# A change to a kernel

A Trainium2 kernel in raw Bass. Each change is traced through the code before it is run; then its result is given, and at the end why.

## The reference

~~~python
import numpy as np
import jax
import jax.numpy as jnp
def _softmax(x, axis=-1):
    return jax.nn.softmax(x, axis=axis)
def _gelu(x):
    return jax.nn.gelu(x, approximate=True)
def _silu(x):
    return jax.nn.silu(x)
def _sigmoid(x):
    return jax.nn.sigmoid(x)
def _layernorm(x, axis=-1, eps=1e-05):
    m = jnp.mean(x, axis=axis, keepdims=True)
    v = jnp.var(x, axis=axis, keepdims=True)
    return (x - m) / jnp.sqrt(v + eps)
def _scatter_add(tgt, idx, src, axis=0):
    return tgt.at[idx].add(src)
def _segment_sum(src, seg, n):
    return jax.ops.segment_sum(src, seg, n)
kernel_name = 'mk_early_fusion_d1_tok_img768_r4_cf69c9'
def setup_inputs(seed: int=0):
    np.random.seed(seed)
    _w = jnp.asarray
    def _rec_inputs():
        import jax
        import jax.numpy as jnp
        _rk = jax.random.key(seed)
        x = -0.000356955 + 1 * jax.random.normal(jax.random.fold_in(_rk, 1), (128, 3, 224, 224), jnp.float32)
        txt = -0.000642543 + 1.41352 * jax.random.normal(jax.random.fold_in(_rk, 2), (128, 77, 192), jnp.float32)
        return (x, txt)
    x, txt = _rec_inputs()
    def _L0_tok_setup():
        import jax, jax.numpy as jnp
        import numpy as np
        P = 16
        IMG = 224
        C = 3
        HID = 192
        NP = (IMG // P) ** 2
        PATCH_DIM = C * P * P
        def _extract_patches(images):
            B, c, H, Wd = images.shape
            x = images.reshape(B, c, H // P, P, Wd // P, P)
            x = x.transpose(0, 2, 4, 1, 3, 5)
            return x.reshape(B, H // P * (Wd // P), c * P * P)
        key = jax.random.key(seed)
        k1, k2, k3, k4 = jax.random.split(key, 4)
        images = jax.random.normal(k1, (128, C, IMG, IMG), dtype=jnp.float32)
        W = jax.random.normal(k2, (HID, PATCH_DIM), dtype=jnp.float32) * PATCH_DIM ** (-0.5)
        b = jax.random.normal(k3, (HID,), dtype=jnp.float32) * 0.01
        pos = jax.random.normal(k4, (1, NP, HID), dtype=jnp.float32)
        return {'images': images, 'W': W, 'b': b, 'pos': pos}
    _L0_tok_all = _L0_tok_setup()
    _L0_tok_in = {k: v for k, v in _L0_tok_all.items() if k in ('W', 'b', 'pos')}
    del _L0_tok_all
    def _L0_attn_setup():
        import jax, jax.numpy as jnp
        import numpy as np
        import math
        EMBED_DIM = 192
        NUM_HEADS = 12
        N_QUBITS = 96
        D_K = N_QUBITS // NUM_HEADS
        key = jax.random.key(seed)
        k1, k2, k3 = jax.random.split(key, 3)
        x = jax.random.normal(k1, (8, 256, EMBED_DIM), dtype=jnp.float32)
        theta = jax.random.uniform(k2, (N_QUBITS,), dtype=jnp.float32, minval=-math.pi, maxval=math.pi)
        W_combine = jax.random.normal(k3, (EMBED_DIM, N_QUBITS), dtype=jnp.float32) / math.sqrt(N_QUBITS)
        return {'x': x, 'theta': theta, 'W_combine': W_combine}
    _L0_attn_all = _L0_attn_setup()
    _L0_attn_in = {k: v for k, v in _L0_attn_all.items() if k in ('theta', 'W_combine')}
    del _L0_attn_all
    def _L0_ffn_setup():
        import jax, jax.numpy as jnp
        import numpy as np
        DIM = 192
        HIDDEN = 192
        NUM_EXPERTS = 4
        B, S = (16, 512)
        key = jax.random.key(seed)
        ks = jax.random.split(key, 7)
        sd = 1.0 / np.sqrt(DIM)
        sh = 1.0 / np.sqrt(HIDDEN)
        return {'x': jax.random.normal(ks[0], (B, S, DIM), dtype=jnp.float32), 'router_w': jax.random.uniform(ks[1], (DIM, NUM_EXPERTS), jnp.float32, -sd, sd), 'router_b': jax.random.uniform(ks[2], (NUM_EXPERTS,), jnp.float32, -sd, sd), 'w1': jax.random.uniform(ks[3], (NUM_EXPERTS, DIM, HIDDEN), jnp.float32, -sd, sd), 'b1': jax.random.uniform(ks[4], (NUM_EXPERTS, HIDDEN), jnp.float32, -sd, sd), 'w2': jax.random.uniform(ks[5], (NUM_EXPERTS, HIDDEN, DIM), jnp.float32, -sd, sd), 'b2': jax.random.uniform(ks[6], (NUM_EXPERTS, DIM), jnp.float32, -sd, sd)}
    _L0_ffn_all = _L0_ffn_setup()
    _L0_ffn_in = {k: v for k, v in _L0_ffn_all.items() if k in ('router_w', 'router_b', 'w1', 'b1', 'w2', 'b2')}
    del _L0_ffn_all
    return {'x': x, 'txt': txt, 'L0_tok_W': _L0_tok_in['W'], 'L0_tok_b': _L0_tok_in['b'], 'L0_tok_pos': _L0_tok_in['pos'], 'L0_attn_theta': _L0_attn_in['theta'], 'L0_attn_W_combine': _L0_attn_in['W_combine'], 'L0_ffn_router_w': _L0_ffn_in['router_w'], 'L0_ffn_router_b': _L0_ffn_in['router_b'], 'L0_ffn_w1': _L0_ffn_in['w1'], 'L0_ffn_b1': _L0_ffn_in['b1'], 'L0_ffn_w2': _L0_ffn_in['w2'], 'L0_ffn_b2': _L0_ffn_in['b2']}
def reference(x, txt, L0_tok_W, L0_tok_b, L0_tok_pos, L0_attn_theta, L0_attn_W_combine, L0_ffn_router_w, L0_ffn_router_b, L0_ffn_w1, L0_ffn_b1, L0_ffn_w2, L0_ffn_b2):
    import jax
    import jax.numpy as jnp
    def _L0_tok_ref(images, W, b, pos):
        import jax, jax.numpy as jnp
        import numpy as np
        P = 16
        IMG = 224
        C = 3
        HID = 192
        NP = (IMG // P) ** 2
        PATCH_DIM = C * P * P
        def _extract_patches(images):
            B, c, H, Wd = images.shape
            x = images.reshape(B, c, H // P, P, Wd // P, P)
            x = x.transpose(0, 2, 4, 1, 3, 5)
            return x.reshape(B, H // P * (Wd // P), c * P * P)
        patches = _extract_patches(images)
        emb = jnp.einsum('bnd,hd->bnh', patches, W) + b
        return emb + pos
    def _L0_attn_ref(x, theta, W_combine):
        import jax, jax.numpy as jnp
        import numpy as np
        import math
        EMBED_DIM = 192
        NUM_HEADS = 12
        N_QUBITS = 96
        D_K = N_QUBITS // NUM_HEADS
        B, S, _ = x.shape
        xs = x[..., :N_QUBITS]
        q_vecs = jnp.cos(xs) * jnp.cos(theta)
        q = q_vecs.reshape(B, S, NUM_HEADS, D_K).transpose(0, 2, 1, 3)
        scores = jnp.einsum('bhsd,bhtd->bhst', q, q) / math.sqrt(D_K)
        probs = jax.nn.softmax(scores, axis=-1)
        attn = jnp.einsum('bhst,bhtd->bhsd', probs, q)
        attn = attn.transpose(0, 2, 1, 3).reshape(B, S, N_QUBITS)
        return attn @ W_combine.T
    def _L0_ffn_ref(x, router_w, router_b, w1, b1, w2, b2):
        import jax, jax.numpy as jnp
        import numpy as np
        DIM = 192
        HIDDEN = 192
        NUM_EXPERTS = 4
        B, S = (16, 512)
        logits = jnp.einsum('bsd,de->bse', x, router_w) + router_b
        probs = jax.nn.softmax(logits, axis=-1)
        idx = jnp.argmax(probs, axis=-1)
        dispatch = jax.nn.one_hot(idx, NUM_EXPERTS, dtype=x.dtype)
        h = jnp.einsum('bsd,edh->besh', x, w1) + b1[None, :, None, :]
        h = jax.nn.gelu(h, approximate=False)
        y = jnp.einsum('besh,ehd->besd', h, w2) + b2[None, :, None, :]
        out = jnp.einsum('besd,bse->bsd', y, dispatch)
        out = out + x
        return out
    h = _L0_tok_ref(x, L0_tok_W, L0_tok_b, L0_tok_pos)
    h = jnp.concatenate([h, txt], axis=1)
    h = h + _L0_attn_ref(_layernorm(h, axis=-1), L0_attn_theta, L0_attn_W_combine)
    h = h + _L0_ffn_ref(_layernorm(h, axis=-1), L0_ffn_router_w, L0_ffn_router_b, L0_ffn_w1, L0_ffn_b1, L0_ffn_w2, L0_ffn_b2)
    return h
_drawn_inputs = setup_inputs
def setup_inputs(seed=0):
    import zlib
    import numpy as np
    out = dict(_drawn_inputs(seed))
    spreads = {}
    factors = {'L0_tok_b': 8.0, 'L0_ffn_b1': 8.0, 'L0_ffn_b2': 3.285}
    for name, (base, spread) in spreads.items():
        noise = np.random.default_rng([zlib.crc32(name.encode()), seed]).standard_normal(out[name].shape)
        drawn = base * np.exp(spread * noise) if base else spread * noise
        out[name] = jnp.asarray(drawn.astype(out[name].dtype))
    for name, factor in factors.items():
        out[name] = (out[name] * factor).astype(out[name].dtype)
    return out
~~~

## The kernel

This version passes the check below. Parts that the changes do not touch are left out, as marked.

~~~python
import numpy as np
import concourse.bass as bass
from concourse import mybir
from contextlib import ExitStack
f32 = mybir.dt.float32
f16 = mybir.dt.float16
ALU = mybir.AluOpType
ACT = mybir.ActivationFunctionType
AX = mybir.AxisListType
B = 128
SLOTS = 2
PAIRS = B // SLOTS
D = 192
TI, TX = 196, 77
T = TI + TX
TS, NT = 98, 3
TP = TS * NT
PD = 768
KP = PD // 128
NQ, NH, DK = 96, 12, 8
NG, HG = 3, 4
KC = 128
KR = T - 2 * KC
TK = 288
NE = 4
HC = NE * D // 128
# ... lines 27 to 31 left out
class At:
    def __init__(self, base, reg=None):
        self.base, self.reg = base, reg
    def n(self, per, c=0):
        v = per * self.base + c
        return v if self.reg is None else self.reg * per + v
    @property
    def first(self):
        return self.reg is None and self.base == 0
    @property
    def last(self):
        return self.reg is None and self.base == PAIRS - 1
    def next(self):
        return At(self.base + 1, self.reg)
    def prev(self):
        return At(self.base - 1, self.reg)
# ... lines 48 to 55 stand in the diff
        self.reg, self.start = reg, self.count
# ... lines 57 to 145 stand in the diff
            if name in mine:
                mine[name](i, *where)
    follow(first_steps())
    follow(pair_steps(At(0), False, True))
    turns = PAIRS - 2
    with eng.Fori(0, turns) as j:
        for t in tallies:
            t.enter(j)
        follow(pair_steps(At(1, j), True, True))
    for t in tallies:
        t.leave(turns)
    follow(pair_steps(At(PAIRS - 1), True, False))
    follow(last_steps())
def early_fusion_kernel(nc, patches, txt, w_patch, b_patch, pos, theta, w_combine, w_router,
                        b_router, w1, b1, w2, b2, out):
    ctx = ExitStack()
    with ctx:
        def sb(name, shape, dt=f32):
            return ctx.enter_context(nc.sbuf_tensor(name, shape, dt))
        def sem(name):
            return ctx.enter_context(nc.semaphore(name))
        w_patch_sb = sb("w_patch_sb", [128, KP, D])
        pos_sb = sb("pos_sb", [TS, 2, D])
        b_patch_sb = sb("b_patch_sb", [TS, D])
        cos_theta = sb("cos_theta", [TS, NQ])
        w_combine_sb = sb("w_combine_sb", [NQ, D])
# ... lines 172 to 174 left out
        w2_sb = sb("w2_sb", [128, HC, D])
        b2_sb = sb("b2_sb", [100, D])
        ident = sb("ident", [128, 128])
# ... lines 178 to 182 left out
        zero = sb("zero", [TS, 1])
        spare = sb("spare", [1, 1])
        x_sb = sb("x_sb", [128, SLOTS, KP, TI])
# ... lines 186 to 197 left out
        qa_T = sb("qa_T", [128, SLOTS, NG, TK], f16)
        qb_T = sb("qb_T", [128, SLOTS, NG, TK], f16)
        qa_rest = sb("qa_rest", [128, SLOTS, NG, 128], f16)
        q_T = sb("q_T", [NQ, SLOTS, 2 * KC + HG * 32])
# ... lines 202 to 207 left out
        attn = sb("attn", [TS, SLOTS, NT, NQ])
        attn_T = sb("attn_T", [NQ, TP])
        h1 = sb("h1", [TS, SLOTS, NT, D])
# ... lines 211 to 213 left out
        x2 = sb("x2", [TS, SLOTS, NT, D])
        resid = sb("resid", [TS, SLOTS, NT, D])
        x2_T = sb("x2_T", [100, 2, SLOTS, TP])
        logit = sb("logit", [TS, NT, NE])
        top = sb("top", [TS, NT])
        ranked = sb("ranked", [TS, NT, NE])
        best = sb("best", [TS, NT])
        onehot = sb("onehot", [TS, NT, 100])
        hidden = sb("hidden", [128, HC, SLOTS, TP])
# ... lines 223 to 231 stand in the diff
        consts_ready = sem("consts_ready")
# ... lines 233 to 255 stand in the diff
        @block.sync
        def _(sp):
            for dst, src in ((w_patch_sb[:], w_patch), (pos_sb[:], pos),
                             (b_patch_sb[:], b_patch.partition_broadcast(TS)),
                             (normed[:, 0, :], theta.partition_broadcast(TS)),
                             (w_combine_sb[:], w_combine), (w_router_sb[:], w_router),
                             (b_router_sb[:], b_router.partition_broadcast(TS)),
                             (w1_sb[0:96, 0, :], w1[0]), (w1_sb[0:96, 1, :], w1[1]),
                             (w2_sb[:], w2), (b2_sb[96:100, :], b2)):
                sp.dma_start(dst, src).then_inc(consts_loaded, 16)
            def load(i, s):
                b = i.n(SLOTS, s)
                if not i.first:
# ... lines 269 to 279 stand in the diff
            sp.wait_ge(consts_made, N_MADE)
            for e in range(NE):
                sp.dma_start(w1_sb[96 + e:97 + e, 1, e * D:(e + 1) * D], b1[e:e + 1, :]).then_inc(consts_loaded, 16)
            for s in range(SLOTS):
                load(At(0), s)
# ... lines 285 to 291 stand in the diff
        def _(pool):
            made = [0]
# ... lines 294 to 297 left out
            make(pool.memset(ident[:], 0.0))
# ... lines 299 to 318 left out
            for g in range(HG):
                for s in range(1):
                    make(pool.memset(v_rest[32 * g:32 * g + KR, :, :, 32 * g + DK:32 * g + DK + 1], 1.0))
            assert made[0] == N_MADE, made
            chain = Tally(2 * SLOTS)
            def link(ins):
                chain.add()
                ins.then_inc(pool_chain, 1)
                pool.wait_ge(pool_chain, chain.now())
# ... lines 328 to 334 stand in the diff
                link(pool.tensor_tensor(rstd[:, s, :], moments[:, :, 1], eps[:], ALU.add))
                pool.tensor_tensor(rstd[:, s, :], rstd[:, s, :], neg_half[:], ALU.pow).then_inc(done, 1)
            def rstd_1(i, s):
                inverse_deviation(rstd1, moments1, ln1_rstd, ln1_stats, i, s)
            def rstd_2(i, s):
                inverse_deviation(rstd2, moments2, ln2_rstd, ln2_stats, i, s)
            def copy_parts(i, s):
                pool.wait_ge(q_split, i.n(2, s + 1))
                pool.tensor_tensor(q_a[:, s, :, 0, :], q_b[:, s, :, 0, :],
                                   zero[:, :, None].to_broadcast([TS, NT * NH, DK]), ALU.add)
                for part in range(1, 4):
                    ins = pool.tensor_copy(q_a[:, s, :, part, :], q_b[:, s, :, part // 2, :])
                ins.then_inc(qa_ready, 1)
            def residual(i, s):
                pool.wait_ge(x2_ready, i.n(2, s + 1))
                pool.tensor_tensor(resid[:, s], h1[:, s], x2[:, s], ALU.add).then_inc(resid_ready, 1)
            run_steps(pool, {"txt": place_text, "ln1_stats": rstd_1, "ln2_stats": rstd_2,
                             "q": copy_parts, "ln2_apply": residual}, [chain])
        @block.scalar
        def _(act):
            act.wait_ge(consts_made, N_MADE)
            act.wait_ge(theta_cos, 1)
# ... lines 357 to 362 left out
            def exponential(i, s, u):
                n = s * UNITS + u
                act.wait_ge(scores_done, i.n(2 * UNITS, n + 1))
                if u == 0 and not i.first:
                    act.wait_ge(pv_done, i.n(2 * NG, NG * (s - 1)))
                group = NG * s + (u - 2) // HG
                if u >= 2 and (u - 2) % HG == 0 and not (i.first and group < 2):
                    act.wait_ge(pv_done, i.n(2 * NG, group - 1))
                src = pair_ps[n % 2]
# ... lines 372 to 375 left out
                else:
                    j, g = divmod(u - 2, HG)
                    a, b = probs[:, (NG * s + j) % 2, g], src[:, :, 0:T]
                act.activation(a, b, ACT.Exp, scale=DK ** -0.5).then_inc(exp_done, 1)
            def gelu(i, s, c):
                act.wait_ge(ffn1_done, i.n(6, 3 * s + c + 1))
                act.activation(hidden[:, 2 * c:2 * c + 2, s, 0:T], pair_ps[(3 * s + c) % 2][:, :, 0:T],
                               ACT.Gelu).then_inc(gelu_done, 1)
            run_steps(act, {"cos": cosine, "score": exponential, "ffn1": gelu}, [])
# ... lines 385 to 398 stand in the diff
                    link(dve.tensor_scalar(tmp, tmp, ROUND, -TWO_PI, ALU.subtract, ALU.mult))
                    link(dve.tensor_tensor(tmp, tmp, x, ALU.add))
                else:
                    link(dve.tensor_scalar(out, tmp, ROUND, -6.28125, ALU.subtract, ALU.mult))
                    link(dve.tensor_tensor(x, out, x, ALU.add))
                    link(dve.tensor_scalar(tmp, tmp, ROUND, 6.28125 - TWO_PI, ALU.subtract, ALU.mult))
                    link(dve.tensor_tensor(tmp, tmp, x, ALU.add))
                return dve.scalar_tensor_tensor(out, tmp, -1.0, tmp, ALU.mult, ALU.max)
            dve.wait_ge(consts_loaded, 16 * N_CONST_DMAS)
            dve.tensor_tensor(pos_sb[:], pos_sb[:], b_patch_sb[:, None, :].to_broadcast([TS, 2, D]),
                              ALU.add).then_inc(consts_ready, 1)
            reduce_angle(cos_x[:, 0, 0, :], normed[:, 0, :], turns_sb[:, 0, :], False).then_inc(theta_cos, 1)
# ... lines 411 to 421 stand in the diff
                link(ins)
                dve.memset(spare[:], 0.0)
                for t in range(NT):
# ... lines 425 to 431 stand in the diff
                dve.wait_ge(ln1_rstd, i.n(2, s + 1))
                for t in range(NT):
                    ins = dve.tensor_scalar(normed[:, t, :], h[:, s, t, 0:NQ], moments1[:, t, 0:1],
                                            rstd1[:, s, t:t + 1], ALU.subtract, ALU.mult)
                link(ins)
                reduce_angle(angle[:, s], normed[:], turns_sb[:], True).then_inc(angle_ready, 1)
            def split_q(i, s):
                dve.wait_ge(cos_ready, i.n(2, s + 1))
                link(dve.tensor_tensor(q[:, s], cos_x[:, s], cos_theta[:, None, :].to_broadcast([TS, NT, NQ]), ALU.mult))
                qv = q[:, s].rearrange("p t (h d) -> p (t h) d", d=DK)
                link(dve.tensor_copy(q_b[:, s, :, 0, :], qv))
# ... lines 443 to 495 stand in the diff
                for t in range(NT):
                    ins = dve.tensor_scalar(x2[:, s, t, :], h1[:, s, t, :], moments2[:, t, 0:1],
# ... lines 498 to 527 stand in the diff
                            "combine": add_attention, "ln2_stats": moments_2, "ln2_apply": norm_2,
                            "x2T": read_x2T, "logits": choose, "hotT": read_hotT, "ffn2": finish},
                      [chain, jobs])
        @block.tensor
# ... lines 532 to 584 stand in the diff
                    pe.wait_ge(gelu_done, i.n(6, n - 1))
                dst = pair_ps[n % 2]
                if u < 2:
                    for x, j in enumerate((0, 1) if u == 0 else (2,)):
                        ins = pe.matmul(dst[:, x, 0:T], qa_rest[:, s, j, :], qb_T[:, s, j, 0:T], start=True, stop=True)
                else:
                    j, g = divmod(u - 2, HG)
                    for c in range(2):
                        ins = pe.matmul(dst[:, c, 0:T], qa_T[32 * g:32 * g + 32, s, j, KC * c:KC * c + KC],
                                        qb_T[32 * g:32 * g + 32, s, j, 0:T], start=True, stop=True)
                ins.then_inc(scores_done, 1)
# ... lines 596 to 604 stand in the diff
                    for g in range(HG):
                        ins = pe.matmul(bank4[32 * g:32 * g + DK + 1, 0:T], v[:, s, c, HG * j + g, :],
                                        probs[:, n % 2, g, c, :], start=False, stop=c == 1)
# ... lines 608 to 659 stand in the diff
                    pe.wait_ge(gelu_done, i.n(6, n - 1))
                for x in range(2):
                    m = 128 * (2 * c + x)
                    pe.matmul(pair_ps[n % 2][:, x, 0:T], w1_sb[0:96, 0, m:m + 128], x2_T[0:96, 0, s, 0:T],
                              start=True, stop=False)
# ... lines 665 to 688 stand in the diff
def kernel(x, txt, L0_tok_W, L0_tok_b, L0_tok_pos, L0_attn_theta, L0_attn_W_combine, L0_ffn_router_w,
           L0_ffn_router_b, L0_ffn_w1, L0_ffn_b1, L0_ffn_w2, L0_ffn_b2):
    import concourse.bacc as bacc
    from concourse.bass_utils import run_bass_kernel_spmd
# ... lines 693 to 717 left out
~~~

## The check

Each version is built for the chip and then run in the instruction-level simulator with its race detector on. The run must end, and the outputs must be finite and agree with the reference within bounds. A version can fail by a data race, a semaphore race, a deadlock, NaN or inf, wrong values, a read of memory that it has not written, or a refusal by the build. The simulator fills memory that was never written with NaN and refuses most reads of bytes that still belong to an earlier tile.

## Change 1, to the kernel above

~~~diff
--- before.py
+++ after.py
@@ -48,8 +48,9 @@
 class Tally:
     def __init__(self, per_loop):
         self.count, self.per_loop, self.reg, self.start = 0, per_loop, None, 0
-    def now(self):
-        return self.count if self.reg is None else self.reg * self.per_loop + self.count
+    def now(self, more=0):
+        n = self.count + more
+        return n if self.reg is None else self.reg * self.per_loop + n
     def add(self):
         self.count += 1
     def enter(self, reg):
@@ -57,89 +58,88 @@
     def leave(self, turns):
         assert self.count - self.start == self.per_loop, (self.count - self.start, self.per_loop)
         self.count, self.reg = self.start + turns * self.per_loop, None
-def attention_steps(i, s, between):
+JOBS = {"patch": 1, "qaT": 1, "qbT": 1, "qfT": 1, "vT": 1, "norm": 1, "attnT": 1, "combine": 2,
+        "x2T": 2, "logits": 1, "hotT": 1, "ffn2": 1}
+JOBS_PER_PAIR = SLOTS * (5 + NG + 1 + 2 + 2 + 1 + 1 + NT)
+BANKS = 3
+assert JOBS_PER_PAIR % BANKS == 0
+def attention_steps(i, s, after):
     for u in range(UNITS):
         yield ("score", i, s, u)
-        if u in (8, 12):
-            yield ("pv", i, s, (u - 8) // 4)
-        if u in (9, 13):
-            yield ("norm", i, s, (u - 9) // 4)
-        yield from between.get(u, [])
-def ffn2_fill(between, g, s, units):
-    for p, u in enumerate(units):
-        between.setdefault(u, []).append(("ffn2", g, s, p, len(units)))
+        yield from after.get(u, [])
 def pair_steps(i, has_prev, has_next):
-    fill = {}
-    if has_prev:
-        ffn2_fill(fill, i.prev(), 0, range(0, 13))
-    yield from attention_steps(i, 0, fill)
-    fill = {0: [("pv", i, 0, 2)], 1: [("norm", i, 0, 2)], 2: [("attnT", i, 0)],
-            3: [("combine", i, 0), ("ln2_stats", i, 0)], 4: [("ln2_apply", i, 0)],
-            5: [("x2T", i, 0)], 6: [("logits", i, 0)], 7: [("hotT", i, 0)]}
-    if has_prev:
-        ffn2_fill(fill, i.prev(), 1, range(6, 14))
-    yield from attention_steps(i, 1, fill)
-    g = i.next()
+    p, g = i.prev(), i.next()
+    def ffn2(s, t):
+        return [("ffn2", p, s, t)] if has_prev else []
+    yield from ffn2(0, 0)
+    yield from attention_steps(i, 0, {
+        2: ffn2(0, 1), 7: [("pv", i, 0, 0)], 8: ffn2(0, 2), 9: [("norm", i, 0, 0)],
+        11: [("pv", i, 0, 1)], 13: [("norm", i, 0, 1)]})
+    yield from attention_steps(i, 1, {
+        1: [("pv", i, 0, 2)], 2: ffn2(1, 0), 3: [("norm", i, 0, 2)], 5: [("attnT", i, 0)],
+        6: [("combine", i, 0), ("ln2_stats", i, 0)], 7: [("pv", i, 1, 0)],
+        8: ffn2(1, 1) + [("ln2_apply", i, 0)], 9: [("norm", i, 1, 0)],
+        10: ffn2(1, 2), 11: [("pv", i, 1, 1), ("x2T", i, 0)], 12: [("logits", i, 0)],
+        13: [("norm", i, 1, 1)]})
     yield ("pv", i, 1, 2)
+    yield ("hotT", i, 0)
     if has_next:
         yield ("txt", g, 0)
-        yield ("patch", g, 0, 0)
+        yield ("patch", g, 0)
     yield ("norm", i, 1, 2)
     if has_next:
-        yield ("patch", g, 0, 1)
         yield ("ln1_stats", g, 0)
+        yield ("txt", g, 1)
+        yield ("patch", g, 1)
     yield ("attnT", i, 1)
     if has_next:
-        yield ("patch", g, 1, 0)
         yield ("ln1_apply", g, 0)
+    yield ("ffn1", i, 0, 0)
     yield ("combine", i, 1)
     yield ("ln2_stats", i, 1)
     if has_next:
-        yield ("txt", g, 1)
-        yield ("patch", g, 1, 1)
+        yield ("cos", g, 0)
+        yield ("ln1_stats", g, 1)
     yield ("ln2_apply", i, 1)
     if has_next:
-        yield ("ln1_stats", g, 1)
-    yield ("x2T", i, 1)
-    if has_next:
         yield ("ln1_apply", g, 1)
-        yield ("cos", g, 0)
         yield ("cos", g, 1)
-    yield ("ffn1", i, 0, 0)
-    yield ("logits", i, 1)
     yield ("ffn1", i, 0, 1)
-    yield ("hotT", i, 1)
     if has_next:
         yield ("q", g, 0)
     yield ("ffn1", i, 0, 2)
-    if has_next:
+    yield ("x2T", i, 1)
+    if has_next:
+        yield ("qbT", g, 0)
+        yield ("qaT", g, 0)
+    yield ("logits", i, 1)
+    if has_next:
+        yield ("qfT", g, 0)
         yield ("q", g, 1)
-        yield ("qaT", g, 0)
-        yield ("qbT", g, 0)
+    yield ("hotT", i, 1)
+    if has_next:
+        yield ("vT", g, 0)
     yield ("ffn1", i, 1, 0)
     if has_next:
-        yield ("qfT", g, 0)
+        yield ("qbT", g, 1)
         yield ("qaT", g, 1)
-        yield ("vT", g, 0)
+        yield ("qfT", g, 1)
     yield ("ffn1", i, 1, 1)
     if has_next:
-        yield ("qbT", g, 1)
-        yield ("qfT", g, 1)
+        yield ("vT", g, 1)
     yield ("ffn1", i, 1, 2)
-    if has_next:
-        yield ("vT", g, 1)
 def first_steps():
     g = At(0)
     for s in range(SLOTS):
         yield ("txt", g, s)
-        yield ("patch", g, s, 0)
-        yield ("patch", g, s, 1)
+        yield ("patch", g, s)
         for step in ("ln1_stats", "ln1_apply", "cos", "q", "qaT", "qbT", "qfT", "vT"):
             yield (step, g, s)
 def last_steps():
     g = At(PAIRS - 1)
     for s in range(SLOTS):
-        yield ("ffn2", g, s, 0, 1)
+        for t in range(NT):
+            yield ("ffn2", g, s, t)
 def run_steps(eng, mine, tallies):
     def follow(steps):
         for name, i, *where in steps:
@@ -223,9 +223,7 @@
         o_sb = sb("o_sb", [TS, SLOTS, NT, D])
         pair_ps = [ctx.enter_context(nc.psum_tensor(f"pair_ps{n}", [128, 2, 512], f32)) for n in (0, 1)]
         bank4 = ctx.enter_context(nc.psum_tensor("bank4", [128, 512], f32))
-        wide = ctx.enter_context(nc.psum_tensor("wide", [128, 1024], f32))
-        narrow = ctx.enter_context(nc.psum_tensor("narrow", [128, 512], f32))
-        narrow16 = narrow[:, :].bitcast(f16)
+        job_banks = [ctx.enter_context(nc.psum_tensor(f"job_bank{n}", [128, 512], f32)) for n in range(BANKS)]
         consts_loaded = sem("consts_loaded")
         consts_made = sem("consts_made")
         theta_cos = sem("theta_cos")
@@ -233,23 +231,17 @@
         x_loaded = [sem(f"x_loaded{s}") for s in range(SLOTS)]
         txt_loaded = [sem(f"txt_loaded{s}") for s in range(SLOTS)]
         stored = [sem(f"stored{s}") for s in range(SLOTS)]
-        patch_done, patch_read = sem("patch_done"), sem("patch_read")
         txt_placed = sem("txt_placed")
         ln1_stats, ln1_rstd, angle_ready, cos_ready = (
             sem("ln1_stats"), sem("ln1_rstd"), sem("angle_ready"), sem("cos_ready"))
         q_split, qa_ready = sem("q_split"), sem("qa_ready")
         scores_done, exp_done = sem("scores_done"), sem("exp_done")
         pv_done, pv_read = sem("pv_done"), sem("pv_read")
-        narrow_done, narrow_read = sem("narrow_done"), sem("narrow_read")
-        combine_done, h1_ready = sem("combine_done"), sem("h1_ready")
+        job_done, job_read = sem("job_done"), sem("job_read")
         ln2_stats, ln2_rstd, x2_ready, resid_ready = (
             sem("ln2_stats"), sem("ln2_rstd"), sem("x2_ready"), sem("resid_ready"))
-        x2T_done, x2T_ready = sem("x2T_done"), sem("x2T_ready")
-        hot_ready = sem("hot_ready")
         ffn1_done, gelu_done = sem("ffn1_done"), sem("gelu_done")
-        ffn2_done, o_ready = sem("ffn2_done"), sem("o_ready")
         dve_chain, pool_chain = sem("dve_chain"), sem("pool_chain")
-        NARROW_PER_PAIR = SLOTS * (NG + 3 + 4)
         N_CONST_DMAS = 11 + NE
         N_MADE = 26
         block = ctx.enter_context(nc.Block())
@@ -269,11 +261,12 @@
                     sp.wait_ge(ln1_stats, i.n(2, s - 1))
                 sp.dma_start(x_sb[:, s], patches[b]).then_inc(x_loaded[s], 16)
                 sp.dma_start(txt_sb[0:TX, s, :], txt[b]).then_inc(txt_loaded[s], 16)
-            def store(i, s, part, parts):
-                if part != parts - 1:
+            jobs = Tally(JOBS_PER_PAIR)
+            def store(i, s, t):
+                if t != NT - 1:
                     return
                 b = i.n(SLOTS, s)
-                sp.wait_ge(o_ready, i.n(2, s + 1))
+                sp.wait_ge(job_read, jobs.now())
                 sp.dma_start(out[b, 0:TI].rearrange("(t p) d -> p t d", p=TS),
                              o_sb[:, s, 0:2, :]).then_inc(stored[s], 16)
                 sp.dma_start(out[b, TI:T], o_sb[0:TX, s, 2, :]).then_inc(stored[s], 16)
@@ -285,7 +278,14 @@
             def load_next(i, s, u):
                 if u == 0 and not i.last:
                     load(i.next(), s)
-            run_steps(sp, {"score": load_next, "ffn2": store}, [])
+            def count(name):
+                def step(i, *where):
+                    for _ in range(JOBS[name]):
+                        jobs.add()
+                    if name == "ffn2":
+                        store(i, *where)
+                return step
+            run_steps(sp, {"score": load_next} | {name: count(name) for name in JOBS}, [jobs])
             for s in range(SLOTS):
                 sp.wait_ge(stored[s], 32 * PAIRS)
         @block.gpsimd
@@ -328,7 +328,7 @@
             def place_text(i, s):
                 pool.wait_ge(txt_loaded[s], i.n(16, 16))
                 if not i.first:
-                    pool.wait_ge(h1_ready, i.n(2, s - 1))
+                    pool.wait_ge(ln2_stats, i.n(2, s - 1))
                 pool.tensor_tensor(h[:, s, 2, :], txt_sb[:, s, :], zero[:].to_broadcast([TS, D]), ALU.add).then_inc(txt_placed, 1)
             def inverse_deviation(rstd, moments, done, stats, i, s):
                 pool.wait_ge(stats, i.n(2, s + 1))
@@ -385,14 +385,17 @@
         @block.vector
         def _(dve):
             chain = Tally(16 * SLOTS)
-            jobs = Tally(NARROW_PER_PAIR)
+            jobs = Tally(JOBS_PER_PAIR)
+            read_at = {}
             def link(ins):
                 chain.add()
                 ins.then_inc(dve_chain, 1)
                 dve.wait_ge(dve_chain, chain.now())
-            def narrow_result():
+            def job_result():
+                bank = job_banks[jobs.count % BANKS]
                 jobs.add()
-                dve.wait_ge(narrow_done, jobs.now())
+                dve.wait_ge(job_done, jobs.now())
+                return bank
             def reduce_angle(out, x, tmp, exact_turns):
                 link(dve.tensor_scalar(tmp, x, 1 / TWO_PI, ROUND, ALU.mult, ALU.add))
                 if exact_turns:
@@ -411,11 +414,10 @@
             dve.wait_ge(theta_cos, 2)
             dve.wait_ge(consts_made, N_MADE)
             dve.wait_ge(consts_ready, 1)
-            def embed(i, s, t):
-                if t == 1:
-                    dve.wait_ge(patch_done, i.n(2, s + 1))
-                    src = bank4[0:TS, :].rearrange("p (t c) -> p t c", t=2)[:, :, 0:D]
-                    dve.tensor_tensor(h[:, s, 0:2, :], src, pos_sb[:], ALU.add).then_inc(patch_read, 1)
+            def embed(i, s):
+                src = job_result()[0:TS, :].rearrange("p (t c) -> p t c", t=2)[:, :, 0:D]
+                dve.tensor_tensor(h[:, s, 0:2, :], src, pos_sb[:], ALU.add).then_inc(job_read, 1)
+                read_at["h", s] = jobs.now()
             def moments(x, stats, mom, done):
                 for t in range(NT):
                     ins = dve.bn_stats(stats[:, t, :], x[:, t, :])
@@ -425,7 +427,7 @@
                     ins = dve.bn_aggr(mom[:, t, :], stats[:, t, :])
                 ins.then_inc(done, 1)
             def moments_1(i, s):
-                dve.wait_ge(patch_read, i.n(2, s + 1))
+                dve.wait_ge(job_read, read_at["h", s])
                 dve.wait_ge(txt_placed, i.n(2, s + 1))
                 moments(h[:, s], stats1, moments1, ln1_stats)
             def angles(i, s):
@@ -443,53 +445,50 @@
                 dve.tensor_copy(q_b[:, s, :, 2, :], qv)
                 dve.tensor_tensor(q_b[:, s, :, 1, :], qv, q_b[:, s, :, 0, :], ALU.subtract)
                 dve.tensor_tensor(q_b[:, s, :, 3, :], qv, q_b[:, s, :, 0, :], ALU.subtract).then_inc(q_split, 1)
-            def parts_T(dst):
-                src = narrow16[:, 0:NG * TP].rearrange("p (j t) -> p j t", j=NG)[:, :, 0:T]
-                return dve.tensor_copy(dst, src)
+            def read_parts_T(dst, src):
+                return dve.tensor_copy(dst, src[:, 0:NG * TP].rearrange("p (j t) -> p j t", j=NG)[:, :, 0:T])
             def read_qaT(i, s):
-                narrow_result()
-                parts_T(qa_T[:, s, :, 0:T])
+                src = job_result()[:, :].bitcast(f16)
+                read_parts_T(qa_T[:, s, :, 0:T], src)
                 for g in range(HG):
-                    src = narrow16[32 * g:32 * g + 32, 0:NG * TP].rearrange("p (j t) -> p j t", j=NG)
-                    ins = dve.tensor_copy(qa_rest[32 * g:32 * g + 32, s, :, 32 * g:32 * g + KR], src[:, :, 2 * KC:T])
-                ins.then_inc(narrow_read, 1)
+                    part = src[32 * g:32 * g + 32, 0:NG * TP].rearrange("p (j t) -> p j t", j=NG)
+                    ins = dve.tensor_copy(qa_rest[32 * g:32 * g + 32, s, :, 32 * g:32 * g + KR], part[:, :, 2 * KC:T])
+                ins.then_inc(job_read, 1)
             def read_qbT(i, s):
-                narrow_result()
-                parts_T(qb_T[:, s, :, 0:T]).then_inc(narrow_read, 1)
+                read_parts_T(qb_T[:, s, :, 0:T], job_result()[:, :].bitcast(f16)).then_inc(job_read, 1)
             def read_qfT(i, s):
-                narrow_result()
-                dve.tensor_copy(q_T[:, s, 0:2 * KC], narrow[0:NQ, 0:2 * KC])
+                src = job_result()
+                dve.tensor_copy(q_T[:, s, 0:2 * KC], src[0:NQ, 0:2 * KC])
                 dve.tensor_copy(q_T[:, s, 2 * KC:].rearrange("p (g t) -> p g t", g=HG)[:, :, 0:KR],
-                                narrow[0:NQ, 2 * KC:T][:, None, :].to_broadcast([NQ, HG, KR])).then_inc(narrow_read, 1)
+                                src[0:NQ, 2 * KC:T][:, None, :].to_broadcast([NQ, HG, KR])).then_inc(job_read, 1)
             def read_vT(i, s):
-                narrow_result()
+                src = job_result()
                 dve.tensor_copy(v[:, s, :, :, 0:DK].rearrange("p c h d -> p (c h) d"),
-                                narrow[:, 0:2 * NQ].rearrange("p (x d) -> p x d", d=DK))
+                                src[:, 0:2 * NQ].rearrange("p (x d) -> p x d", d=DK))
                 for g in range(HG):
-                    src = narrow[32 * g:32 * g + 32, 2 * NQ:3 * NQ].rearrange("p (j x) -> p j x", j=NG)
+                    part = src[32 * g:32 * g + 32, 2 * NQ:3 * NQ].rearrange("p (j x) -> p j x", j=NG)
                     ins = dve.tensor_copy(v_rest[32 * g:32 * g + 32, s, :, 32 * g:32 * g + DK],
-                                          src[:, :, DK * g:DK * g + DK])
-                ins.then_inc(narrow_read, 1)
+                                          part[:, :, DK * g:DK * g + DK])
+                ins.then_inc(job_read, 1)
             def read_pv(i, s, j):
                 n = NG * s + j
                 dve.wait_ge(pv_done, i.n(2 * NG, n + 1))
                 dve.tensor_copy(o_T[:, n % 2, 0:T], bank4[:, 0:T]).then_inc(pv_read, 1)
             def normalise(i, s, j):
-                narrow_result()
-                src = narrow[0:TS, 0:NT * 128].rearrange("p (t g x) -> p t g x", t=NT, g=HG)
+                src = job_result()[0:TS, 0:NT * 128].rearrange("p (t g x) -> p t g x", t=NT, g=HG)
                 link(dve.reciprocal(recip[:], src[:, :, :, DK].rearrange("p t g -> p (t g)")))
                 dst = attn[:, s, :, 32 * j:32 * j + 32].rearrange("p t (g d) -> p t g d", d=DK)
                 rv = recip[:].rearrange("p (t g) -> p t g", t=NT)[:, :, :, None].to_broadcast([TS, NT, HG, DK])
-                dve.tensor_tensor(dst, src[:, :, :, 0:DK], rv, ALU.mult).then_inc(narrow_read, 1)
+                dve.tensor_tensor(dst, src[:, :, :, 0:DK], rv, ALU.mult).then_inc(job_read, 1)
             def read_attnT(i, s):
-                narrow_result()
-                dve.tensor_copy(attn_T[:], narrow[0:NQ, 0:TP]).then_inc(narrow_read, 1)
-            wide_tiles = wide[0:TS, :].rearrange("p (t c) -> p t c", t=4)[:, 0:NT, 0:D]
+                dve.tensor_copy(attn_T[:], job_result()[0:NQ, 0:TP]).then_inc(job_read, 1)
             def add_attention(i, s):
-                dve.wait_ge(combine_done, i.n(2, s + 1))
-                dve.tensor_tensor(h1[:, s], wide_tiles, h[:, s], ALU.add).then_inc(h1_ready, 1)
+                src = job_result()[0:TS, :].rearrange("p (t c) -> p t c", t=2)[:, :, 0:D]
+                dve.tensor_tensor(h1[:, s, 0:2, :], src, h[:, s, 0:2, :], ALU.add).then_inc(job_read, 1)
+                dve.tensor_tensor(h1[:, s, 2, :], job_result()[0:TS, 0:D], h[:, s, 2, :], ALU.add).then_inc(job_read, 1)
+                read_at["h1", s] = jobs.now()
             def moments_2(i, s):
-                dve.wait_ge(h1_ready, i.n(2, s + 1))
+                dve.wait_ge(job_read, read_at["h1", s])
                 moments(h1[:, s], stats2, moments2, ln2_stats)
             def norm_2(i, s):
                 dve.wait_ge(ln2_rstd, i.n(2, s + 1))
@@ -498,30 +497,26 @@
                                             rstd2[:, s, t:t + 1], ALU.subtract, ALU.mult)
                 ins.then_inc(x2_ready, 1)
             def read_x2T(i, s):
-                dve.wait_ge(x2T_done, i.n(2, s + 1))
-                dve.tensor_copy(x2_T[0:96, :, s, :],
-                                wide[0:96, :].rearrange("p (c t) -> p c t", c=2)[:, :, 0:TP]).then_inc(x2T_ready, 1)
+                for c in range(2):
+                    dve.tensor_copy(x2_T[0:96, c, s, :], job_result()[0:96, 0:TP]).then_inc(job_read, 1)
             def choose(i, s):
-                narrow_result()
-                src = narrow[0:TS, 0:NT * NE].rearrange("p (t e) -> p t e", e=NE)
+                src = job_result()[0:TS, 0:NT * NE].rearrange("p (t e) -> p t e", e=NE)
                 link(dve.tensor_tensor(logit[:], src, b_router_sb[:, None, :].to_broadcast([TS, NT, NE]), ALU.add))
                 link(dve.tensor_reduce(top[:], logit[:], AX.X, ALU.max))
                 link(dve.tensor_tensor(ranked[:], logit[:], top[:, :, None].to_broadcast([TS, NT, NE]), ALU.is_equal))
                 link(dve.tensor_tensor(ranked[:], ranked[:], order[:, None, :].to_broadcast([TS, NT, NE]), ALU.mult))
                 link(dve.tensor_reduce(best[:], ranked[:], AX.X, ALU.max))
                 dve.tensor_tensor(onehot[:, :, 96:100], ranked[:], best[:, :, None].to_broadcast([TS, NT, NE]),
-                                  ALU.is_equal).then_inc(narrow_read, 1)
+                                  ALU.is_equal).then_inc(job_read, 1)
             def read_hotT(i, s):
-                narrow_result()
-                dve.tensor_copy(x2_T[96:100, 1, s, :], narrow[96:100, 0:TP]).then_inc(narrow_read, 1)
-            def finish(i, s, part, parts):
-                if part != parts - 1:
-                    return
-                dve.wait_ge(ffn2_done, i.n(2, s + 1))
-                dve.wait_ge(resid_ready, i.n(2, s + 1))
-                if not i.first:
-                    dve.wait_ge(stored[s], i.n(32))
-                dve.tensor_tensor(o_sb[:, s], wide_tiles, resid[:, s], ALU.add).then_inc(o_ready, 1)
+                dve.tensor_copy(x2_T[96:100, 1, s, :], job_result()[96:100, 0:TP]).then_inc(job_read, 1)
+            def finish(i, s, t):
+                src = job_result()
+                if t == 0:
+                    dve.wait_ge(resid_ready, i.n(2, s + 1))
+                    if not i.first:
+                        dve.wait_ge(stored[s], i.n(32))
+                dve.tensor_tensor(o_sb[:, s, t, :], src[0:TS, 0:D], resid[:, s, t, :], ALU.add).then_inc(job_read, 1)
             run_steps(dve, {"patch": embed, "ln1_stats": moments_1, "ln1_apply": angles, "q": split_q,
                             "qaT": read_qaT, "qbT": read_qbT, "qfT": read_qfT, "vT": read_vT,
                             "pv": read_pv, "norm": normalise, "attnT": read_attnT,
@@ -532,53 +527,53 @@
         def _(pe):
             pe.wait_ge(consts_made, N_MADE)
             pe.wait_ge(consts_loaded, 16 * N_CONST_DMAS)
-            jobs = Tally(NARROW_PER_PAIR)
-            def narrow_free():
-                if jobs.reg is not None or jobs.count:
-                    pe.wait_ge(narrow_read, jobs.now())
+            jobs = Tally(JOBS_PER_PAIR)
+            read_at = {}
+            def job_bank():
+                bank = job_banks[jobs.count % BANKS]
                 jobs.add()
-            def patch(i, s, t):
-                if t == 0:
-                    pe.wait_ge(x_loaded[s], i.n(16, 16))
-                    if s == 1:
-                        pe.wait_ge(patch_read, i.n(2, 1))
-                    elif not i.first:
-                        pe.wait_ge(pv_read, i.n(2 * NG))
-                for k in range(KP):
-                    ins = pe.matmul(bank4[0:TS, 256 * t:256 * t + D], x_sb[:, s, k, TS * t:TS * t + TS],
-                                    w_patch_sb[:, k, :], start=k == 0, stop=k == KP - 1)
-                if t == 1:
-                    ins.then_inc(patch_done, 1)
+                if jobs.reg is not None or jobs.count > BANKS:
+                    pe.wait_ge(job_read, jobs.now(-BANKS))
+                return bank
+            def patch(i, s):
+                pe.wait_ge(x_loaded[s], i.n(16, 16))
+                bank = job_bank()
+                for t in range(2):
+                    for k in range(KP):
+                        ins = pe.matmul(bank[0:TS, 256 * t:256 * t + D], x_sb[:, s, k, TS * t:TS * t + TS],
+                                        w_patch_sb[:, k, :], start=k == 0, stop=k == KP - 1)
+                ins.then_inc(job_done, 1)
             def parts_T(src, s):
+                dst = job_bank()[:, :].bitcast(f16)
                 for j in range(NG):
                     for t in range(NT):
                         at = t * NH + HG * j
-                        ins = pe.transpose(narrow16[:, j * TP + t * TS:j * TP + (t + 1) * TS],
+                        ins = pe.transpose(dst[:, j * TP + t * TS:j * TP + (t + 1) * TS],
                                            src[:, s, at:at + HG].rearrange("p h x d -> p (h x d)"),
                                            ident16[0:TS, 0:TS])
-                ins.then_inc(narrow_done, 1)
+                ins.then_inc(job_done, 1)
             def qaT(i, s):
                 pe.wait_ge(qa_ready, i.n(2, s + 1))
-                narrow_free()
                 parts_T(q_a, s)
             def qbT(i, s):
                 pe.wait_ge(q_split, i.n(2, s + 1))
-                narrow_free()
                 parts_T(q_b, s)
             def qfT(i, s):
-                narrow_free()
-                for t in range(NT):
-                    ins = pe.transpose(narrow[0:NQ, TS * t:TS * t + TS], q[:, s, t, :], ident[0:TS, 0:TS])
-                ins.then_inc(narrow_done, 1)
+                bank = job_bank()
+                for t in range(NT):
+                    ins = pe.transpose(bank[0:NQ, TS * t:TS * t + TS], q[:, s, t, :], ident[0:TS, 0:TS])
+                ins.then_inc(job_done, 1)
+                read_at["q_T", s] = jobs.now()
             def vT(i, s):
-                narrow_free()
+                bank = job_bank()
+                pe.wait_ge(job_read, read_at["q_T", s])
                 for c in range(2):
-                    pe.transpose(narrow[:, NQ * c:NQ * c + NQ], q_T[:, s, KC * c:KC * c + KC], ident[0:NQ, 0:NQ])
-                pe.transpose(narrow[:, 2 * NQ:3 * NQ], q_T[:, s, 2 * KC:], ident[0:NQ, 0:NQ]).then_inc(narrow_done, 1)
+                    pe.transpose(bank[:, NQ * c:NQ * c + NQ], q_T[:, s, KC * c:KC * c + KC], ident[0:NQ, 0:NQ])
+                pe.transpose(bank[:, 2 * NQ:3 * NQ], q_T[:, s, 2 * KC:], ident[0:NQ, 0:NQ]).then_inc(job_done, 1)
             def score(i, s, u):
                 n = s * UNITS + u
-                if u == 0:
-                    pe.wait_ge(narrow_read, jobs.now())
+                if u == 0 and s == 0:
+                    pe.wait_ge(job_read, jobs.now(0 if i.first else -1))
                 if n >= 2:
                     pe.wait_ge(exp_done, i.n(2 * UNITS, n - 1))
                 elif not i.first:
@@ -596,9 +591,7 @@
             def pv(i, s, j):
                 n = NG * s + j
                 pe.wait_ge(exp_done, i.n(2 * UNITS, UNITS * s + 2 + HG * (j + 1)))
-                if n == 0:
-                    pe.wait_ge(patch_read, i.n(2, 2))
-                else:
+                if n > 0 or not i.first:
                     pe.wait_ge(pv_read, i.n(2 * NG, n))
                 pe.matmul(bank4[:, 0:T], v_rest[:, s, j, :], probs_rest[:, s, j, :], start=True, stop=False)
                 for c in range(2):
@@ -608,52 +601,56 @@
                 ins.then_inc(pv_done, 1)
             def norm(i, s, j):
                 pe.wait_ge(pv_read, i.n(2 * NG, NG * s + j + 1))
-                narrow_free()
-                for t in range(NT):
-                    ins = pe.transpose(narrow[0:TS, 128 * t:128 * t + 128],
+                bank = job_bank()
+                for t in range(NT):
+                    ins = pe.transpose(bank[0:TS, 128 * t:128 * t + 128],
                                        o_T[:, (NG * s + j) % 2, TS * t:TS * t + TS], ident[:])
-                ins.then_inc(narrow_done, 1)
+                ins.then_inc(job_done, 1)
+                read_at["attn", s] = jobs.now()
             def attnT(i, s):
-                narrow_free()
-                for t in range(NT):
-                    ins = pe.transpose(narrow[0:NQ, TS * t:TS * t + TS], attn[:, s, t, :], ident[0:TS, 0:TS])
-                ins.then_inc(narrow_done, 1)
+                bank = job_bank()
+                pe.wait_ge(job_read, read_at["attn", s])
+                for t in range(NT):
+                    ins = pe.transpose(bank[0:NQ, TS * t:TS * t + TS], attn[:, s, t, :], ident[0:TS, 0:TS])
+                ins.then_inc(job_done, 1)
+                read_at["attn_T", s] = jobs.now()
             def combine(i, s):
-                pe.wait_ge(narrow_read, jobs.now())
-                if not i.first:
-                    pe.wait_ge(o_ready, i.n(2, s - 1))
-                elif s == 1:
-                    pe.wait_ge(x2T_ready, 1)
-                for t in range(NT):
-                    ins = pe.matmul(wide[0:TS, 256 * t:256 * t + D], attn_T[:, TS * t:TS * t + TS],
-                                    w_combine_sb[:], start=True, stop=True)
-                ins.then_inc(combine_done, 1)
+                for tiles in ((0, 1), (2,)):
+                    bank = job_bank()
+                    pe.wait_ge(job_read, read_at["attn_T", s])
+                    for x, t in enumerate(tiles):
+                        ins = pe.matmul(bank[0:TS, 256 * x:256 * x + D], attn_T[:, TS * t:TS * t + TS],
+                                        w_combine_sb[:], start=True, stop=True)
+                    ins.then_inc(job_done, 1)
             def x2T(i, s):
                 pe.wait_ge(x2_ready, i.n(2, s + 1))
                 for c in range(2):
+                    bank = job_bank()
                     for t in range(NT):
-                        ins = pe.transpose(wide[0:96, 512 * c + TS * t:512 * c + TS * t + TS],
-                                           x2[:, s, t, 96 * c:96 * c + 96], ident[0:TS, 0:TS])
-                ins.then_inc(x2T_done, 1)
+                        ins = pe.transpose(bank[0:96, TS * t:TS * t + TS], x2[:, s, t, 96 * c:96 * c + 96],
+                                           ident[0:TS, 0:TS])
+                    ins.then_inc(job_done, 1)
+                read_at["x2_T", s] = jobs.now()
             def logits(i, s):
-                pe.wait_ge(x2T_ready, i.n(2, s + 1))
-                narrow_free()
+                bank = job_bank()
+                pe.wait_ge(job_read, read_at["x2_T", s])
                 for t in range(NT):
                     for c in range(2):
-                        ins = pe.matmul(narrow[0:TS, NE * t:NE * t + NE], x2_T[0:96, c, s, TS * t:TS * t + TS],
+                        ins = pe.matmul(bank[0:TS, NE * t:NE * t + NE], x2_T[0:96, c, s, TS * t:TS * t + TS],
                                         w_router_sb[:, c, :], start=c == 0, stop=c == 1)
-                ins.then_inc(narrow_done, 1)
-            hot_at = [None, None]
+                ins.then_inc(job_done, 1)
+                read_at["onehot", s] = jobs.now()
             def hotT(i, s):
-                narrow_free()
-                for t in range(NT):
-                    ins = pe.transpose(narrow[0:100, TS * t:TS * t + TS], onehot[:, t, :], ident[0:TS, 0:TS])
-                ins.then_inc(narrow_done, 1)
-                hot_at[s] = jobs.now()
+                bank = job_bank()
+                pe.wait_ge(job_read, read_at["onehot", s])
+                for t in range(NT):
+                    ins = pe.transpose(bank[0:100, TS * t:TS * t + TS], onehot[:, t, :], ident[0:TS, 0:TS])
+                ins.then_inc(job_done, 1)
+                read_at["hot_T", s] = jobs.now()
             def ffn1(i, s, c):
                 n = 3 * s + c
                 if c == 0:
-                    pe.wait_ge(narrow_read, hot_at[s])
+                    pe.wait_ge(job_read, read_at["hot_T", s])
                 if n < 2:
                     pe.wait_ge(exp_done, i.n(2 * UNITS, 2 * UNITS - 1 + n))
                 else:
@@ -665,24 +662,14 @@
                     ins = pe.matmul(pair_ps[n % 2][:, x, 0:T], w1_sb[0:100, 1, m:m + 128], x2_T[0:100, 1, s, 0:T],
                                     start=False, stop=True)
                 ins.then_inc(ffn1_done, 1)
-            def ffn2(i, s, part, parts):
-                total = NT * (HC + 1)
-                if part == 0:
+            def ffn2(i, s, t):
+                if t == 0:
                     pe.wait_ge(gelu_done, i.n(6, 3 * s + 3))
-                    if parts == 1 and s == 1:
-                        pe.wait_ge(o_ready, i.n(2, 1))
-                    else:
-                        pe.wait_ge(x2T_ready, i.n(2, 2 + s))
-                for k in range(part * total // parts, (part + 1) * total // parts):
-                    t, m = divmod(k, HC + 1)
-                    dst = wide[0:TS, 256 * t:256 * t + D]
-                    tok = slice(TS * t, TS * t + TS)
-                    if m < HC:
-                        ins = pe.matmul(dst, hidden[:, m, s, tok], w2_sb[:, m, :], start=m == 0, stop=False)
-                    else:
-                        ins = pe.matmul(dst, x2_T[96:100, 1, s, tok], b2_sb[96:100, :], start=False, stop=True)
-                if part == parts - 1:
-                    ins.then_inc(ffn2_done, 1)
+                dst = job_bank()[0:TS, 0:D]
+                tok = slice(TS * t, TS * t + TS)
+                for m in range(HC):
+                    pe.matmul(dst, hidden[:, m, s, tok], w2_sb[:, m, :], start=m == 0, stop=False)
+                pe.matmul(dst, x2_T[96:100, 1, s, tok], b2_sb[96:100, :], start=False, stop=True).then_inc(job_done, 1)
             run_steps(pe, {"patch": patch, "qaT": qaT, "qbT": qbT, "qfT": qfT, "vT": vT, "score": score,
                            "pv": pv, "norm": norm, "attnT": attnT, "combine": combine, "x2T": x2T,
                            "logits": logits, "hotT": hotT, "ffn1": ffn1, "ffn2": ffn2}, [jobs])
~~~

### Trace

1. The diff, in order.
- `Tally.now(more=0)` gains an offset.
- `JOBS`, `JOBS_PER_PAIR` and `BANKS = 3` are new. `pair_steps` is reordered, and "patch" and "ffn2" get new arguments there and in `first_steps` and `last_steps`.
- PSUM: `wide` (two banks) and `narrow` (one) become three `job_banks`. `bank4` keeps only the pv results.
- Semaphores: `job_done` and `job_read` replace the patch, narrow, combine, h1, x2T, hot, ffn2 and o ones.
- SP counts jobs and `store` waits on `job_read`.
- Pool: `place_text` waits on `ln2_stats`.
- DVE: every reader of a job bank takes `job_result()`, and `read_at` holds wait values.
- PE: every producer of a job takes `job_bank()`, with `read_at` for some of the inputs. `score` waits on `job_read` once per pair.

2. Do the counts agree? `JOBS_PER_PAIR` = 2*(5+3+1+2+2+1+1+3) = 36. A loop turn has per slot: patch, qaT, qbT, qfT, vT (5), norm (3), attnT (1), combine (2), x2T (2), logits (1), hotT (1), ffn2 (3) = 18, so 36. `first_steps` gives 10, and pair 0 without ffn2 gives 30, so the loop enters at 40. The assertion in `leave` holds. 36 % 3 = 0, so the static `jobs.count % BANKS` names the same bank on every turn.

3. Is a bank reused too early? Job n uses bank (n-1)%3 and waits `jobs.now(-BANKS)`, which is n-3, the previous user of that bank. Jobs 1 to 3 skip the wait. DVE alone increments `job_read`, once per job, in the shared step order, and combine and x2T take two each on both engines. PSUM reuse is ordered. Six groups' worth of columns never share a bank beyond one job; two `start=True` groups in patch run one after the other on disjoint columns, so clearing bits harms nothing.

4. Can `read_at` be stale across turns? Each key is set and used inside one `pair_steps` trace: h from patch to ln1_stats, q_T from qfT to vT, attn from norm 2 to attnT, attn_T to combine, x2_T to logits, onehot to hotT, hot_T to ffn1, h1 to ln2_stats. None crosses the back edge.

5. `score` at u=0, s=0: pair 0 waits for all 10 jobs. Later pairs have just issued ffn2(p,0,0), and `now(-1)` covers everything before it, both slots' vT included. Slot 1 needs no further wait.

6. Do exp and pv lock? pv(0,0) follows score 7 and needs exp_done 6, while score 7 already needed 6. Exp at u=10 needs pv_done 6i+1, given by that pv. Slot 1: pv(0,2) after its u=1 needs 14, and score n=15 needed 14. Exp at u=6 (group 4) needs 6i+3, given by it. Exp at u=10 needs 6i+4, given by pv(1,0) after u=7. Nothing circular appears.

7. SP: `store` counts its own step before `sp.wait_ge(job_read, jobs.now())`, so it waits for the t=2 read. `finish` waits `stored[s]` of 32*i, the preceding pair's stores. `load` waits on the preceding pair's `ln1_stats`, which follows the patch job's read and `txt_placed`. These close.

8. Pool: `place_text(g,1)` now stands before ("combine", i, 1). Its wait is 2(i+1)+0 = 2i+2, which is `ln2_stats` of pair i slot 1. Does Pool block DVE? Pool has already done rstd_1(g,0), which is what DVE needs for ln1_apply(g,0). DVE then reaches combine(i,1) and ln2_stats(i,1) with no further Pool result. No deadlock, and tile 2 of `h[:, 1]` is preserved until it has been used.

9. Are tiles 0 and 1 of `h[:, 1]` preserved likewise? Their writer is `embed(g,1)`: `dve.tensor_tensor(h[:, s, 0:2, :], src, pos_sb[:], ALU.add)`. It waits only for its own job. The new order after pv(i,1,2) on DVE is: hotT(i,0), patch(g,0), norm(i,1,2), ln1_stats(g,0), patch(g,1), attnT(i,1), ln1_apply(g,0), combine(i,1). So `embed(g,1)` is issued ahead of `add_attention(i,1)`, which reads `h[:, s, 0:2, :]` with s=1. The old order had the second half of the patch step, where `embed` did its work, after combine(i,1).

10. With numbers, pair 0: slot 1 holds image 1. `embed(At(1),1)` puts the embedding of image 3 in `h[:, 1, 0:2, :]`. Then `add_attention(At(0),1)` forms h1 for image 1 as its own attention plus image 3's embedding, for tokens 0 to 195. Token rows from 196 stay right. A middle turn i does the same, with image 2i+1 receiving image 2i+3. Pair 63 has no next pair, so image 127 is right. `h` has a slot index but no pair index in any printed access, so no second copy saves the old rows. Slot 0 is safe: combine(i,0) runs after u=6, before patch(g,0).

11. Would the race detector object first? Both accesses are on DVE. `embed(g,1)` increments `job_read`. PE's combine waits `read_at["attn_T", s]`, a later job, before its `job_done`, and `add_attention` waits on that. The write is therefore ordered before the read: a consistent order, but the wrong one. The value is finite.

12. The shared single-slot buffers. `moments1`: ln1_stats(g,1) comes after ln1_apply(g,0). `moments2`, `attn_T` and `onehot`: each slot 1 write comes after slot 0's consumer, ordered through `job_done` or the rstd semaphores. `o_T`: read_pv n writes only after norm n-2 in PE order. `resid` and `h1` of the next pair follow `finish`. `cos` and gelu on ACT: cos(g,0) needs ln1_apply(g,0), issued earlier; cos(g,1) needs ln1_apply(g,1), which needs no pending gelu. No hang shows. Some initialisations and `cosine` are left out, and the finding on `h` does not rest on them.

13. Weighing: the overwrite of `h[:, 1, 0:2, :]` is certain on every schedule, because both instructions sit in one engine's stream. It replaces an embedding of order one with another image's in 63 of 128 images, far outside any plausible bound. No race, deadlock or NaN was found ahead of it. The forecast is a run that ends with finite but wrong values.

Verdict before the run: it gives wrong values (chance of passing: 3 in 100).

### Result

The version gave wrong values.

~~~text
output 0 (128, 273, 192): relative error 5.638e-01 (under 2e-2 is asked for); farthest at (29, 169, 109): 5.96729850769043 for -5.934765338897705
~~~

## Trying a fix

Steps 9 and 10 found this fault. The message's element (29, 169, 109) fits: image 29 is slot 1 of pair 14, and token 169 lies in `h[:, s, 0:2, :]`, where `embed` put image 31's embedding before `add_attention` read. Relative error 5.638e-01 is far above 2e-2.

~~~diff
--- before.py
+++ after.py
@@ -91,5 +91,4 @@
         yield ("ln1_stats", g, 0)
         yield ("txt", g, 1)
-        yield ("patch", g, 1)
     yield ("attnT", i, 1)
     if has_next:
@@ -100,4 +99,5 @@
     if has_next:
         yield ("cos", g, 0)
+        yield ("patch", g, 1)
         yield ("ln1_stats", g, 1)
     yield ("ln2_apply", i, 1)
~~~

The patch job of slot 1 now follows ("ln2_stats", i, 1), whose `moments_2` waits for `job_read` of both combine reads, so `embed` writes after them. All engines follow the same list; the total stays 36 and banks still rotate by three. Pool's `place_text` gets its `ln2_stats` before DVE needs `txt_placed`, so no cycle appears. The remaining risk is a value fault elsewhere in the reordered steps that the first one hid. Chance of passing: 92 in 100.

The patched version passed the check.

The run confirms that nothing else failed the check behind the wrong values; it was not run on a chip. The patch cures the fault: `add_attention(i,1)` now reads `h[:, 1, 0:2, :]` before `embed(g,1)` writes it. It gives up part of the reordering, slot 1's patch job ahead of `attnT(i,1)` and `combine(i,1)`. A second copy of the old rows would be another place to mend. Both hunks form one move.

## Why change 1 failed

`h` has one buffer per slot, with no pair index, so the next pair's `embed` may write a slot's rows only after the current pair's `add_attention` has read them. In slot 1 nothing inside `embed` waits for that read; the step order provides it, by putting the wait of `moments_2` between the two. In the passing kernel before the change, `embed` wrote only at `t == 1`, and `("patch", g, 1, 1)` stood after `("combine", i, 1)`.

A chip would be harmed too: the code itself orders the overwrite first (not run).

The trace in hindsight. Steps 9 and 10 decided it: the DVE order was listed and the overwritten rows were followed to the images. Step 11 explained why values and not a race came first.

One statement is too broad. Step 4 says "Each key is set and used inside one `pair_steps` trace"; the keys for h and q_T are also set and used inside `first_steps`. Its conclusion that none crosses the back edge stands.

The first result settles that the build accepts the version and that it runs to its end with no race reported before the values. The patched version's pass bears out steps 2 to 8 and 12 in outcome: the job counts, the bank rotation and the other single-slot buffers held. Step 12 left `cosine` and some initialisations open as left-out lines; nothing in the finding rested on them.

To carry over. When a change moves the next iteration's producer earlier in a shared step order, list every later reader of that buffer from the current iteration. If the buffer has no iteration index, semaphores may order the overwrite first, and a race detector then stays silent.
